# A change to a kernel

A Trainium2 kernel in raw Bass. Each change is traced through the code before it is run; then its result is given, and at the end why.

## The kernel

This version passes the check below.

~~~python
from contextlib import ExitStack
import numpy as np
import concourse.bass as bass
from concourse import mybir
P = 128
B = 2048
F = 40
D = 32
NS = 4
N = B // NS
NT = N // P
GS = P // D
NG = F // GS
OHG = 2
GG = NG - OHG
PV = 125
SLOT = 4
SPT = D // SLOT
STEPS = [(gs, gd) for gs in range(NG) for gd in range(gs + 1)]
ROW = [g * (g + 1) // 2 for g in range(NG + 1)]
OWN = [(3, 0, 0), (0, 1, 0), (0, 2, 0), (2, 3, 0), (1, 2, 1), (1, 3, 1)]
NJ = len(STEPS)
KT = (NJ + SPT - 1) // SPT
UNITS = [2 if gs != gd else 1 for gs, gd in STEPS]
UOFF = [sum(UNITS[:j]) for j in range(NJ + 1)]
NU = UOFF[-1]
LAST = NJ - 1
H1, H2 = 512, 256
RING = 3
PR = 4
WR = 5
WC = 4
NWC = (NJ + WC - 1) // WC
STAGES = 3
SR = 4
ZC = 3
OR = 5
DENSE = 16
SELW = D + (SPT - 1) * SLOT
ALU = mybir.AluOpType
ACT = mybir.ActivationFunctionType
F32, F32R, BF16, F16, I32 = (mybir.dt.float32, mybir.dt.float32r, mybir.dt.bfloat16, mybir.dt.float16,
                             mybir.dt.int32)
EARLY = 3
HOT_LEAD = 2
EARLY_TURN_AT = {2: 50}
def turn_at(s, j):
    table = FIRST_TURN_AT if is_first(s) else TURN_AT
    return next((g for g in table if table[g] == j), None)
def lookups_at(s, j, kts):
    spread = FIRST_LOOKUP_AT if is_first(s) else LOOKUP_AT
    return [(g, k) for g, (a, b) in enumerate(spread) for k in range(kts[g]) if a + k * (b - a) // kts[g] == j]
def is_first(s):
    return isinstance(s, int) and s == 0
def take_at(s, j):
    return next((g for g, (a, b) in enumerate(FIRST_LOOKUP_AT if is_first(s) else LOOKUP_AT) if b - 1 == j), None)
FIRST_TURN_AT = {3: 0, 4: 5, 5: 10, 6: 16, 7: 23, 8: 30, 9: 38}
TURN_AT = {3: 0, 4: 2, 5: 8, 6: 16, 7: 22, 8: 28, 9: 32}
FIRST_LOOKUP_AT = [(39, 45), (45, 50)]
LOOKUP_AT = [(33, 41), (44, 49)]
MOVE_AT = {0: 47, 1: 50}
SPLIT_AT = {c: 8 + 2 * (c - KT) for c in range(KT, NWC)}
MLP_AT = [(3, 8), (9, 16), (17, 22), (23, 28), (29, 32), (41, 43), (43, 44)]
MLP_K = [KT] * (H1 // P) + [H1 // P] * (H2 // P) + [H2 // P]
NM = len(MLP_K)
ZCOPY_AT = 29
def mlp_at(j):
    return [(t, k) for t, (a, b) in enumerate(MLP_AT) for k in range(MLP_K[t])
            if a + k * (b - a) // MLP_K[t] == j]
def ring_slot(u):
    return 1 if u == NU - 1 else u % RING
def unit_before(u):
    return next(v for v in range(u - 1, -NU, -1) if ring_slot(v % NU) == ring_slot(u))
def stack_slot(g):
    return (g - 1) % (SR - 1) if g else SR - 1
def row_before(g):
    return next((back, r) for back, rows in ((0, range(g - 1, -1, -1)), (1, range(NG - 1, -1, -1)))
                for r in rows if stack_slot(r) == stack_slot(g))
def z_tile_done(j):
    return j // SPT if j % SPT == SPT - 1 or j == NJ - 1 else None
def build(nc, vocab, ids_oh, ids_g, ctxT, w_pairs, w1, w2, vecs, consts, tables, scratch,
          w_parts, out):
    kts = [vocab[g * GS] // PV for g in range(OHG)]
    KTM = max(kts)
    OHSTEPS = sum(kts)
    assert all(v == kts[i // GS] * PV for i, v in enumerate(vocab[:OHG * GS]))
    with ExitStack() as ctx:
        def sb(name, shape, dt):
            return ctx.enter_context(nc.sbuf_tensor(name, shape, dt))
        def sem(name):
            return ctx.enter_context(nc.semaphore(name))
        ring = ctx.enter_context(nc.psum_tensor("ring", [P, RING, 2, N], F32))
        zbank = ctx.enter_context(nc.psum_tensor("zbank", [P, N], F32))
        misc = ctx.enter_context(nc.psum_tensor("misc", [P, N], F32))
        wst = sb("wst", [P, WR, GS, P], F32R)
        stack = sb("stack", [P, SR, GS, N], F32R)
        ehi = sb("ehi", [P, N], F32R)
        elo = sb("elo", [P, N], F32R)
        w1s = sb("w1s", [P, KT, H1], F32)
        w2s = sb("w2s", [P, H1 // P, H2], F32)
        vec = sb("vec", [P, 8], F32)
        con = sb("con", [P, consts.shape[1]], F32)
        enat = sb("enat", [P, GG, NT, P], F32)
        eT = sb("eT", [P, NG, N], F32)
        enext = sb("enext", [P, OHG, N], F32)
        idx = sb("idx", [P, GG, NT, GS], I32)
        idraw = sb("idraw", [P, OHG * GS * B // P], I32)
        idhalf = sb("idhalf", [P, OHG * GS * B // P], F16)
        idb = sb("idb", [P, OHG, GS, N], F16)
        hot = sb("hot", [P, OR, GS, N], BF16)
        tsplit = [sb(f"tsplit{g}", [P, 3, GS, kts[g], D], BF16) for g in range(OHG)]
        prod = sb("prod", [P, PR, 2, N], F32)
        zcur = sb("zcur", [P, ZC, N], F32)
        zprev = sb("zprev", [P, KT, N], F32)
        def taken_to(g):
            return enext[:, g] if g < OHG else eT[:, g]
        h1 = sb("h1", [P, H1 // P, N], F32)
        h2 = sb("h2", [P, H2 // P, N], F32)
        yrow = sb("yrow", [1, N], F32)
        dense = sb("dense", [DENSE, N], F32)
        def stage(g):
            return h1[:].rearrange("p k n -> p (k n)")[0:PV, (g % 2) * GS * KTM * D:(g % 2 + 1) * GS * KTM * D]\
                .rearrange("p (f k d) -> p f k d", f=GS, d=D)
        def rest(g):
            return h2[:].rearrange("p k n -> p (k n)")[0:PV, 0:GS * KTM * D].rearrange("p (f k d) -> p f k d", f=GS, d=D)
        def w_raw(c):
            return w1s[0:w_rows(c), c % KT]
        def w_part(c, part):
            return prod[0:w_rows(c), c, part] if c < PR else zprev[0:w_rows(c), part * STAGES + (c - PR) % STAGES]
        def w_rows(c):
            return min(WC, NJ - c * WC) * D
        sel = con[:, 0:SELW]
        dsel = con[0:DENSE, SELW:SELW + GS * D]
        c0 = SELW + GS * D
        vcol = [con[:, c0 + g * KTM:c0 + (g + 1) * KTM] for g in range(OHG)]
        ident = con[:, c0 + OHG * KTM:c0 + OHG * KTM + P]
        b1c, b2c, w3c = vec[:, 0:4], vec[:, 4:6], vec[:, 6:8]
        idraw_in = sem("idraw_in")
        idhalf_ready = sem("idhalf_ready")
        idhalf_out = sem("idhalf_out")
        con_in = sem("con_in")
        vec_in = sem("vec_in")
        wraw_in = [sem(f"wraw_in{c}") for c in range(NWC)]
        w_hi = sem("w_hi")
        w_lo = sem("w_lo")
        w_out = [sem(f"w_out{c}") for c in range(NWC)]
        w_in = [sem(f"w_in{i}") for i in range(WR)]
        elo_ready = sem("elo_ready")
        elo_stacked = sem("elo_stacked")
        stack_in = [sem(f"stack_in{i}") for i in range(SR)]
        w1_in = sem("w1_in")
        w2_in = sem("w2_in")
        table_in = [sem(f"table_in{g}") for g in range(OHG)]
        part_hi = sem("part_hi")
        part_rest = sem("part_rest")
        part_mid = sem("part_mid")
        part_lo = sem("part_lo")
        idb_in = [sem(f"idb_in{g}") for g in range(OHG)]
        idx_in = [sem(f"idx_in{g}") for g in range(GG)]
        gathered = [sem(f"gathered{g}") for g in range(GG)]
        dense_in = sem("dense_in")
        hot_ready = sem("hot_ready")
        hot_used = sem("hot_used")
        turned = sem("turned")
        mlp_ready = sem("mlp_ready")
        et_ready = sem("et_ready")
        et_moved = sem("et_moved")
        ehi_stacked = sem("ehi_stacked")
        mlp_ev = sem("mlp_ev")
        u_ready = sem("u_ready")
        multiplied = sem("multiplied")
        reduced = sem("reduced")
        z_ev = sem("z_ev")
        z_moved = sem("z_moved")
        y_stored = sem("y_stored")
        pool_passed = sem("pool_passed")
        pe_passed = sem("pe_passed")
        def last_dst(t):
            return ring[:, t % RING, 0] if t else misc[:]
        block = ctx.enter_context(nc.Block())
        def stacks(s, g):
            per_slice = sum(stack_slot(r) == stack_slot(g) for r in range(NG))
            return 32 * (s * per_slice + sum(stack_slot(r) == stack_slot(g) for r in range(g + 1)))
        def wait_apart(eng, s, value, passed):
            eng.wait_ge(s, value)
            eng.sem_inc(passed, 1)
        @block.sync
        def _(sp):
            def load_raw(c):
                sp.dma_start(w_raw(c), w_pairs[c * WC * D:c * WC * D + w_rows(c)]).then_inc(wraw_in[c], 16)
            def load_ids_broadcast(s):
                for g in range(OHG):
                    src = scratch.rearrange("(g f s n) -> s g f n", g=OHG, f=GS, s=NS)[s, g]
                    sp.dma_start(idb[:, g], src.partition_broadcast(P)).then_inc(idb_in[g], 16)
            def load_indices(s, g):
                sp.wait_ge(gathered[g - OHG], s * (16 * NT * GS))
                sp.dma_start(idx[:, g - OHG], ids_g[s, :, g - OHG]).then_inc(idx_in[g - OHG], 16)
            def build_stack(s, g):
                slot = stack_slot(g)
                sp.wait_ge(ehi_stacked, s * NG + g + 1)
                sp.dma_start(stack[D:2 * D, slot].bitcast(F32), stack[0:D, slot].bitcast(F32)).then_inc(stack_in[slot], 16)
                sp.wait_ge(elo_stacked, s * NG + g + 1)
                sp.dma_start(stack[3 * D:4 * D, slot].bitcast(F32), stack[2 * D:3 * D, slot].bitcast(F32)).then_inc(stack_in[slot], 16)
            def slice_loads(s, last=False):
                if not last:
                    sp.wait_ge(hot_ready, s * OHSTEPS + OHSTEPS)
                    load_ids_broadcast(s + 1)
                    load_indices(s + 1, OHG)
                if not is_first(s):
                    sp.wait_ge(reduced, s * NU)
                    sp.dma_start(dense[:], ctxT[s]).then_inc(dense_in, 16)
                for j in range(NJ):
                    if is_first(s):
                        for c in SPLIT_AT:
                            if SPLIT_AT[c] == j:
                                store_parts(c)
                    g = turn_at(s, j)
                    if g is not None:
                        build_stack(s, g)
                        if not last:
                            load_indices(s + 1, g)
                if is_first(s):
                    sp.wait_ge(w_lo, NWC)
                    sp.dma_start(w1s[:], w1).then_inc(w1_in, 16)
                    sp.dma_start(w2s[:], w2).then_inc(w2_in, 16)
                if not last:
                    for g in range(EARLY):
                        build_stack(s + 1, g)
            def store_parts(c):
                sp.wait_ge(w_lo, c + 1)
                for part in range(2):
                    n = w_rows(c) // D
                    sp.dma_start(w_parts[c * WC:c * WC + n, part], w_part(c, part)).then_inc(w_out[c], 16)
                if c + KT < NWC:
                    load_raw(c + KT)
            sp.dma_start(idraw[:], ids_oh).then_inc(idraw_in, 16)
            load_raw(0)
            load_raw(1)
            sp.wait_ge(idhalf_ready, 1)
            sp.dma_start(scratch.rearrange("(p n) -> p n", p=P), idhalf[:]).then_inc(idhalf_out, 16)
            sp.dma_start(idx[:, 0], ids_g[0, :, 0]).then_inc(idx_in[0], 16)
            sp.dma_start(con[:], consts).then_inc(con_in, 16)
            load_raw(2)
            load_raw(3)
            sp.wait_ge(idhalf_out, 16)
            load_ids_broadcast(0)
            for c in range(4, KT):
                load_raw(c)
            for c in range(KT):
                store_parts(c)
            sp.dma_start(dense[:], ctxT[0]).then_inc(dense_in, 16)
            for g in range(EARLY):
                build_stack(0, g)
            sp.dma_start(vec[:], vecs).then_inc(vec_in, 16)
            slice_loads(0)
            with sp.Fori(1, NS - 1) as s:
                slice_loads(s)
            slice_loads(NS - 1, last=True)
        @block.gpsimd
        def _(pool):
            def gather_slice(s):
                for g in range(GG):
                    pool.wait_ge(idx_in[g], s * 16 + 16)
                    if not is_first(s):
                        wait_apart(pool, turned, (s - 1) * GG + g + 1, pool_passed)
                    for f in range(GS):
                        for t in range(NT):
                            pool.indirect_dma_start(
                                out=enat[:, g, t, f * D:(f + 1) * D], out_offset=None,
                                in_=tables[(OHG + g) * GS + f],
                                in_offset=bass.IndirectOffsetOnAxis(ap=idx[:, g, t, f:f + 1], axis=0),
                            ).then_inc(gathered[g], 16)
            gather_slice(0)
            with pool.Fori(1, NS) as s:
                gather_slice(s)
        @block.vector
        def _(dve):
            def split_tables(g):
                dve.wait_ge(part_hi, g + 1)
                if g:
                    dve.wait_ge(part_lo, g)
                nc.vector.tensor_tensor(rest(g), stage(g), tsplit[g][0:PV, 0], ALU.subtract).then_inc(part_rest, 1)
                dve.wait_ge(part_mid, g + 1)
                nc.vector.tensor_tensor(tsplit[g][0:PV, 2], rest(g), tsplit[g][0:PV, 1],
                                        ALU.subtract).then_inc(part_lo, 1)
            def build_hot(s, g, k):
                n = sum(kts[:g]) + k
                if k == 0:
                    dve.wait_ge(idb_in[g], s * 16 + 16)
                if n >= OR:
                    dve.wait_ge(hot_used, s * OHSTEPS + (n - OR + 1))
                elif n == 0 and not is_first(s):
                    dve.wait_ge(hot_used, s * OHSTEPS)
                nc.vector.tensor_scalar(hot[0:PV, n % OR], idb[0:PV, g], vcol[g][0:PV, k:k + 1],
                                        None, ALU.is_equal).then_inc(hot_ready, 1)
            def split_w(c):
                dve.wait_ge(w_hi, c + 1)
                if c >= PR + STAGES:
                    dve.wait_ge(w_out[c - STAGES], 16 * 2)
                nc.vector.tensor_tensor(w_part(c, 1).bitcast(F32R), w_raw(c), w_part(c, 0),
                                        ALU.subtract).then_inc(w_lo, 1)
            def low_parts(s, g):
                dve.wait_ge(et_ready, s * NG + g + 1)
                if g or not is_first(s):
                    dve.wait_ge(elo_stacked, s * NG + g)
                nc.vector.tensor_tensor(elo[:], taken_to(g), ehi[:].bitcast(F32),
                                        ALU.subtract).then_inc(elo_ready, 1)
            def multiply(s, last=False):
                for j, (gs, gd) in enumerate(STEPS):
                    if not last:
                        for g, k in lookups_at(s, j + HOT_LEAD, kts):
                            build_hot(s + 1, g, k)
                    for u in range(UOFF[j], UOFF[j + 1]):
                        dve.wait_ge(u_ready, s * NU + u + 1)
                        if j in (0, 2):
                            dve.wait_ge(et_moved, s * OHG + gd + 1)
                        if u >= PR or not is_first(s):
                            dve.wait_ge(reduced, s * NU + (u - PR + 1))
                        elif u < PR:
                            dve.wait_ge(w_out[u], 16 * 2)
                        e_d = eT[:, gd:gd + 1, :].to_broadcast([P, 2, N])
                        nc.vector.tensor_tensor(prod[:, u % PR], ring[:, ring_slot(u)], e_d,
                                                ALU.mult).then_inc(multiplied, 1)
                        if u == UOFF[j + 1] - 1:
                            g = turn_at(s, j - 1)
                            if g is not None:
                                low_parts(s, g)
                            if not last:
                                for g in EARLY_TURN_AT:
                                    if EARLY_TURN_AT[g] == j - 1:
                                        low_parts(s + 1, g)
                                g = take_at(s, j - 1)
                                if g is not None:
                                    low_parts(s + 1, g)
                    if is_first(s):
                        for c in SPLIT_AT:
                            if SPLIT_AT[c] == j:
                                split_w(c)
            dve.wait_ge(idraw_in, 16)
            nc.vector.tensor_copy(idhalf[:], idraw[:]).then_inc(idhalf_ready, 1)
            for c in range(PR):
                split_w(c)
            for g in range(OHG):
                split_tables(g)
            dve.wait_ge(con_in, 16)
            for g in range(OHG):
                for k in range(kts[g]):
                    build_hot(0, g, k)
                if g == 0:
                    for c in range(PR, KT):
                        split_w(c)
            for g in range(EARLY):
                low_parts(0, g)
            multiply(0)
            with dve.Fori(1, NS - 1) as s:
                multiply(s)
            multiply(NS - 1, last=True)
        @block.scalar
        def _(act):
            def take_group(s, g):
                if g >= OHG and not is_first(s):
                    act.wait_ge(multiplied, (s - 1) * NU + UOFF[ROW[NG - 1] + g + 1])
                nc.scalar.activation(ehi[:], misc[:], ACT.Copy)
                nc.scalar.activation(taken_to(g), misc[:], ACT.Copy).then_inc(et_ready, 1)
                back, row = row_before(g)
                if not (back and is_first(s)):
                    act.wait_ge(u_ready, (s - back) * NU + UOFF[ROW[row + 1]])
                act.wait_ge(et_ready, s * NG + g + 1)
                for f in range(GS):
                    cp = nc.scalar.activation(stack[0:D, stack_slot(g), f], taken_to(g)[f * D:(f + 1) * D], ACT.Copy)
                cp.then_inc(ehi_stacked, 1)
                act.wait_ge(elo_ready, s * NG + g + 1)
                for f in range(GS):
                    cp = nc.scalar.activation(stack[2 * D:3 * D, stack_slot(g), f], elo[f * D:(f + 1) * D].bitcast(F32), ACT.Copy)
                cp.then_inc(elo_stacked, 1)
            def move_group(s, g):
                if not is_first(s):
                    act.wait_ge(multiplied, (s - 1) * NU + UOFF[ROW[NG - 1] + g + 1])
                nc.scalar.activation(eT[:, g], enext[:, g], ACT.Copy).then_inc(et_moved, 1)
            def load_w(s, j):
                if is_first(s):
                    act.wait_ge(w_out[j // WC], 16 * 2)
                act.dma_start(wst[:, j % WR].bitcast(F32), w_parts[j].partition_broadcast(2)).then_inc(w_in[j % WR], 16)
            def split_w(c):
                act.wait_ge(wraw_in[c], 16)
                if c >= PR + STAGES:
                    act.wait_ge(w_out[c - STAGES], 16 * 2)
                nc.scalar.activation(w_part(c, 0).bitcast(F32R), w_raw(c), ACT.Copy).then_inc(w_hi, 1)
            def take_z(s, k):
                dst = zcur[:, k] if k < ZC else zprev[:, k]
                nc.scalar.activation(dst, zbank[:], ACT.Copy).then_inc(z_ev, 1)
            def take_mlp(t, done, src):
                act.wait_ge(mlp_ready, done + t + 1)
                if t < H1 // P:
                    nc.scalar.activation(h1[:, t], src, ACT.Relu, bias=b1c[:, t:t + 1]).then_inc(mlp_ev, 1)
                elif t < NM - 1:
                    m = t - H1 // P
                    nc.scalar.activation(h2[:, m], src, ACT.Relu, bias=b2c[:, m:m + 1]).then_inc(mlp_ev, 1)
                else:
                    nc.scalar.activation(yrow[:], src[0:1], ACT.Copy).then_inc(mlp_ev, 1)
            def store_y(s):
                act.wait_ge(mlp_ev, s * NM + NM)
                act.dma_start(out[s], yrow[:]).then_inc(y_stored, 16)
            def slice_copies(s, last=False):
                if not is_first(s):
                    act.wait_ge(reduced, s * NU)
                    take_z(s - 1, KT - 1)
                for j in range(NJ):
                    if is_first(s):
                        for c in SPLIT_AT:
                            if SPLIT_AT[c] == j:
                                split_w(c)
                    if j + WR < NJ or not last:
                        act.wait_ge(u_ready, s * NU + UOFF[j + 1])
                        load_w(s + (j + WR) // NJ, (j + WR) % NJ)
                    k = z_tile_done(j - 1) if j else None
                    if k is not None:
                        act.wait_ge(reduced, s * NU + UOFF[j])
                        take_z(s, k)
                    g = turn_at(s, j)
                    if g is not None:
                        act.wait_ge(turned, s * GG + (g - OHG + 1))
                        take_group(s, g)
                    for g in EARLY_TURN_AT:
                        if EARLY_TURN_AT[g] == j and not last:
                            act.wait_ge(turned, (s + 1) * GG + (g - OHG + 1))
                            take_group(s + 1, g)
                    if not is_first(s):
                        for t, k in mlp_at(j):
                            if k == MLP_K[t] - 1:
                                take_mlp(t, (s - 1) * NM, misc[:])
                                if t == NM - 1:
                                    store_y(s - 1)
                    if j == ZCOPY_AT:
                        if is_first(s):
                            for c in range(NWC - STAGES, NWC):
                                act.wait_ge(w_out[c], 16 * 2)
                        act.wait_ge(z_ev, s * KT + ZC)
                        nc.scalar.activation(zprev[:, 0:ZC], zcur[:], ACT.Copy).then_inc(z_moved, 1)
                    g = take_at(s, j)
                    if g is not None and not last:
                        act.wait_ge(hot_used, (s + 1) * OHSTEPS + sum(kts[:g + 1]))
                        take_group(s + 1, g)
                    for g in MOVE_AT:
                        if MOVE_AT[g] == j and not last:
                            move_group(s + 1, g)
            for g in range(OHG):
                for f in range(GS):
                    act.dma_start(stage(g)[:, f], tables[g * GS + f].rearrange("(p k) d -> p k d", k=kts[g]))\
                       .then_inc(table_in[g], 16)
            for c in range(PR):
                split_w(c)
            for g in range(OHG):
                act.wait_ge(table_in[g], 16 * GS)
                nc.scalar.activation(tsplit[g][0:PV, 0], stage(g), ACT.Copy).then_inc(part_hi, 1)
                act.wait_ge(part_rest, g + 1)
                nc.scalar.activation(tsplit[g][0:PV, 1], rest(g), ACT.Copy).then_inc(part_mid, 1)
            for g in range(1, GG):
                act.dma_start(idx[:, g], ids_g[0, :, g]).then_inc(idx_in[g], 16)
            for c in range(PR, KT):
                split_w(c)
            for g in range(EARLY):
                if g < OHG:
                    act.wait_ge(hot_used, sum(kts[:g + 1]))
                else:
                    act.wait_ge(turned, g - OHG + 1)
                take_group(0, g)
                if g < OHG:
                    move_group(0, g)
                if g == 0:
                    for j in range(WR):
                        load_w(0, j)
            slice_copies(0)
            act.wait_ge(vec_in, 16)
            with act.Fori(1, NS - 1) as s:
                slice_copies(s)
            slice_copies(NS - 1, last=True)
            act.wait_ge(reduced, NS * NU)
            take_z(NS - 1, KT - 1)
            for t in range(NM):
                take_mlp(t, (NS - 1) * NM, last_dst(t))
            store_y(NS - 1)
            act.wait_ge(y_stored, NS * 16)
        @block.tensor
        def _(pe):
            def look_up(s, g, k):
                n = sum(kts[:g]) + k
                if k == 0 and is_first(s):
                    pe.wait_ge(part_lo, g + 1)
                pe.wait_ge(hot_ready, s * OHSTEPS + n + 1)
                for part in range(3):
                    for f in range(GS):
                        mm = nc.tensor.matmul(misc[f * D:(f + 1) * D], tsplit[g][0:PV, part, f, k],
                                              hot[0:PV, n % OR, f], start=(k == 0 and part == 0),
                                              stop=(k == kts[g] - 1 and part == 2))
                mm.then_inc(hot_used, 1)
            def turn(s, g):
                pe.wait_ge(gathered[g - OHG], s * (16 * NT * GS) + 16 * NT * GS)
                for t in range(NT):
                    mm = nc.tensor.transpose(misc[:, t * P:(t + 1) * P], enat[:, g - OHG, t], ident)
                mm.then_inc(turned, 1)
            def make_unit(s, u):
                j = next(i for i in range(NJ) if UOFF[i + 1] > u)
                gs, gd = STEPS[j]
                h = u - UOFF[j]
                if h == 0:
                    if gd == 0:
                        pe.wait_ge(stack_in[stack_slot(gs)], stacks(s, gs))
                    pe.wait_ge(w_in[j % WR], (s * (NJ // WR) + j // WR + 1) * 16)
                v = unit_before(u)
                if v >= 0 or not is_first(s):
                    pe.wait_ge(multiplied, s * NU + v + 1)
                if gs != gd:
                    parts = [(2 * h + i, i) for i in range(2)]
                else:
                    parts = [(a, i) for i in range(2) for a in sorted({a for a, d, half in OWN if half == i})]
                for n, (a, i) in enumerate(parts):
                    mm = nc.tensor.matmul(ring[:, ring_slot(u), i], wst[:, j % WR, a], stack[:, stack_slot(gs), a],
                                          start=(n == 0 or parts[n - 1][1] != i),
                                          stop=(n == len(parts) - 1 or parts[n + 1][1] != i))
                mm.then_inc(u_ready, 1)
            def reduce(s, j):
                gs, gd = STEPS[j]
                k, m = j // SPT, j % SPT
                pick = sel[:, SELW - D - m * SLOT:SELW - m * SLOT]
                if m == 0 and (k or not is_first(s)):
                    pe.wait_ge(z_ev, s * KT + k)
                in_tile = range(k * SPT, j)
                last = z_tile_done(j) is not None
                if last and k == KT - 1:
                    if is_first(s):
                        pe.wait_ge(dense_in, 16)
                    else:
                        wait_apart(pe, dense_in, s * 16 + 16, pe_passed)
                    for a in range(GS):
                        nc.tensor.matmul(zbank[a * D:(a + 1) * D], dsel[:, a * D:(a + 1) * D], dense[:],
                                         start=False, stop=(gs == gd and a >= 2), skip_group_check=True)
                u = UOFF[j]
                if gs != gd:
                    for h in range(2):
                        pe.wait_ge(multiplied, s * NU + u + h + 1)
                        for i in range(2):
                            a = 2 * h + i
                            fresh = m == 0 or (a >= 2 and all(STEPS[q][0] == STEPS[q][1] for q in in_tile))
                            mm = nc.tensor.matmul(zbank[a * D:(a + 1) * D], pick, prod[:, (u + h) % PR, i],
                                                  start=fresh, stop=last, skip_group_check=True)
                        mm.then_inc(reduced, 1)
                else:
                    pe.wait_ge(multiplied, s * NU + u + 1)
                    for i in range(2):
                        mm = nc.tensor.matmul(zbank[i * D:(i + 1) * D], pick, prod[:, u % PR, i],
                                              start=(m == 0), stop=last, skip_group_check=True)
                    mm.then_inc(reduced, 1)
            def mlp(s, t, k, dst):
                if t < H1 // P:
                    if t == 0 and k == 0:
                        pe.wait_ge(z_moved, s + 1)
                    if t == 0 and k >= ZC:
                        pe.wait_ge(z_ev, s * KT + k + 1)
                    w, x = w1s[:, k, t * P:(t + 1) * P], zprev[:, k]
                elif t < NM - 1:
                    if k == 0:
                        pe.wait_ge(mlp_ev, s * NM + H1 // P)
                    m = t - H1 // P
                    w, x = w2s[:, k, m * P:(m + 1) * P], h1[:, k]
                else:
                    if k == 0:
                        pe.wait_ge(mlp_ev, s * NM + NM - 1)
                    w, x, dst = w3c[:, k:k + 1], h2[:, k], dst[0:1]
                mm = nc.tensor.matmul(dst, w, x, start=(k == 0), stop=(k == MLP_K[t] - 1))
                if k == MLP_K[t] - 1:
                    mm.then_inc(mlp_ready, 1)
            def slice_steps(s, last=False):
                misc_free = (et_ready, s * NG + EARLY)
                for j in range(NJ):
                    if j < LAST:
                        make_unit(s, UOFF[j + 1])
                    elif not last:
                        make_unit(s + 1, 0)
                    if j:
                        reduce(s, j - 1)
                    elif not is_first(s):
                        reduce(s - 1, LAST)
                    if j < LAST and UNITS[j + 1] == 2:
                        make_unit(s, UOFF[j + 1] + 1)
                    g = turn_at(s, j)
                    if g is not None:
                        pe.wait_ge(*misc_free)
                        turn(s, g)
                        misc_free = (et_ready, s * NG + g + 1)
                    for g in EARLY_TURN_AT:
                        if EARLY_TURN_AT[g] == j and not last:
                            pe.wait_ge(*misc_free)
                            turn(s + 1, g)
                            misc_free = (et_ready, (s + 1) * NG + g + 1)
                    if not is_first(s):
                        for t, k in mlp_at(j):
                            if k == 0:
                                pe.wait_ge(*misc_free)
                                misc_free = (mlp_ev, (s - 1) * NM + t + 1)
                            mlp(s - 1, t, k, misc[:])
                    if not last:
                        for g, k in lookups_at(s, j, kts):
                            if k == 0:
                                pe.wait_ge(*misc_free)
                                misc_free = (et_ready, (s + 1) * NG + g + 1)
                            look_up(s + 1, g, k)
                    elif LAST - KT < j < LAST:
                        if j == LAST - KT + 1:
                            pe.wait_ge(*misc_free)
                        mlp(s, 0, j - (LAST - KT + 1), last_dst(0))
            pe.wait_ge(con_in, 16)
            for g in range(EARLY):
                if g:
                    pe.wait_ge(et_ready, g)
                if g < OHG:
                    for k in range(kts[g]):
                        look_up(0, g, k)
                else:
                    make_unit(0, 0)
                    turn(0, g)
            slice_steps(0)
            pe.wait_ge(w1_in, 16)
            pe.wait_ge(w2_in, 16)
            pe.wait_ge(vec_in, 16)
            with pe.Fori(1, NS - 1) as s:
                slice_steps(s)
            slice_steps(NS - 1, last=True)
            reduce(NS - 1, LAST)
            for t in range(NM):
                if t == 1:
                    pe.wait_ge(multiplied, NS * NU)
                if t > RING:
                    pe.wait_ge(mlp_ev, (NS - 1) * NM + t - RING + 1)
                for k in range(0 if t else KT - 1, MLP_K[t]):
                    mlp(NS - 1, t, k, last_dst(t))
def field_order(vocab):
    small = sorted((f for f in range(F) if vocab[f] % PV == 0), key=lambda f: (vocab[f], f))[:OHG * GS]
    return small + [f for f in range(F) if f not in small]
def pair_index(i, j):
    return i * (2 * F - i - 1) // 2 + (j - i - 1)
def lay_out_pairs(W, order):
    def mat(src, dst):
        return W[pair_index(src, dst)] if src < dst else W[pair_index(dst, src)].T
    pairs = np.zeros((NJ, D, GS, GS, D), W.dtype)
    for j, (gs, gd) in enumerate(STEPS):
        for a in range(GS):
            for b in range(GS):
                if gs != gd or any((a, b) == own[:2] for own in OWN):
                    pairs[j, :, a, b] = mat(order[gs * GS + a], order[gd * GS + b])
    return pairs.reshape(NJ * D, GS * P)
def top_rows(order):
    rows = np.zeros((P, KT), np.int64)
    for j, (gs, gd) in enumerate(STEPS):
        k, m = j // SPT, j % SPT
        for a in range(GS):
            for q in range(GS):
                if gs != gd:
                    pair = (order[gs * GS + a], order[gd * GS + q])
                elif any((q, a) == own[1:] for own in OWN):
                    source = next(own[0] for own in OWN if (q, a) == own[1:])
                    pair = (order[gs * GS + source], order[gs * GS + q])
                else:
                    continue
                rows[a * D + m * SLOT + q, k] = pair_index(min(pair), max(pair))
    for a in range(GS):
        for r in range(SLOT):
            rows[a * D + (SPT - 1) * SLOT + r, KT - 1] = F * (F - 1) // 2 + a * SLOT + r
    return rows
def constants(kts):
    KTM = max(kts)
    sel = np.zeros((P, SELW), np.float32)
    sel[np.arange(P), SELW - D + np.arange(P) // D] = 1
    dsel = np.zeros((P, GS * D), np.float32)
    for r in range(DENSE):
        dsel[r, (r // SLOT) * D + (SPT - 1) * SLOT + r % SLOT] = 1
    vcol = np.zeros((P, len(kts), KTM), np.float32)
    for g, k in enumerate(kts):
        vcol[:, g, :k] = np.arange(P)[:, None] * k + np.arange(k)
    return np.concatenate([sel, dsel, vcol.reshape(P, -1), np.eye(P, dtype=np.float32)], axis=1)
def kernel(dense_ctx, ids, W_top1, b_top1, W_top2, b_top2, W_top3, L0_rec_W, **tables):
    import numpy as _np
    import concourse.bacc as _bacc
    from concourse import mybir as _mybir
    from concourse.bass_utils import run_bass_kernel_spmd as _run
    tabs = [_np.asarray(tables[f"tbl_{f}"]) for f in range(F)]
    order = field_order([t.shape[0] for t in tabs])
    vocab = [tabs[f].shape[0] for f in order]
    kts = [vocab[g * GS] // PV for g in range(OHG)]
    idT = _np.asarray(ids).T[order]
    noh = OHG * GS
    w_pairs = lay_out_pairs(_np.asarray(L0_rec_W), order)
    arrays = {
        "ids_oh": idT[:noh].reshape(P, -1),
        "ids_g": idT[noh:].reshape(GG, GS, NS, NT, P).transpose(2, 4, 0, 3, 1),
        "ctxT": _np.asarray(dense_ctx).reshape(NS, N, DENSE).transpose(0, 2, 1),
        "w_pairs": w_pairs,
        "w1": _np.asarray(W_top1)[top_rows(order)],
        "w2": _np.asarray(W_top2).reshape(H1 // P, P, H2).transpose(1, 0, 2),
        "vecs": _np.concatenate([_np.asarray(x).reshape(-1, P).T for x in (b_top1, b_top2, W_top3)], axis=1),
        "consts": constants(kts),
    }
    for i, f in enumerate(order):
        arrays[f"table{i}"] = tabs[f]
    arrays = {k: _np.ascontiguousarray(v) for k, v in arrays.items()}
    nc = _bacc.Bacc("TRN2", target_bir_lowering=False, num_devices=1)
    ap = {k: nc.dram_tensor(k, v.shape, _mybir.dt.from_np(v.dtype), kind="ExternalInput").ap()
          for k, v in arrays.items()}
    scratch = nc.dram_tensor("scratch", (noh * B,), F16, kind="Internal").ap()
    w_parts = nc.dram_tensor("w_parts", (NJ, 2, D, GS * P), F32, kind="Internal").ap()
    out = nc.dram_tensor("y", (NS, 1, N), F32, kind="ExternalOutput").ap()
    build(nc, vocab, ap["ids_oh"], ap["ids_g"], ap["ctxT"], ap["w_pairs"], ap["w1"], ap["w2"], ap["vecs"],
          ap["consts"], [ap[f"table{i}"] for i in range(F)], scratch, w_parts, out)
    r = _run(nc, [arrays], core_ids=[0])
    return r.results[0]["y"].reshape(B, 1)
~~~

## The check

Each version is built for the chip and then run in the instruction-level simulator with its race detector on. The run must end, and the outputs must be finite and agree with the reference within bounds. A version can fail by a data race, a semaphore race, a deadlock, NaN or inf, wrong values, a read of memory that it has not written, or a refusal by the build. The simulator fills memory that was never written with NaN and refuses most reads of bytes that still belong to an earlier tile.

## Change 1, to the kernel above

~~~diff
--- before.py
+++ after.py
@@ -54,9 +54,15 @@
     return isinstance(s, int) and s == 0
 def take_at(s, j):
     return next((g for g, (a, b) in enumerate(FIRST_LOOKUP_AT if is_first(s) else LOOKUP_AT) if b - 1 == j), None)
+def nth(s, g):
+    steps = [(step, 0, group) for group, step in FIRST_TURN_AT.items()]
+    steps += [(step, 1, group) for group, step in EARLY_TURN_AT.items()]
+    steps += [(b - 1, 1, group) for group, (a, b) in enumerate(FIRST_LOOKUP_AT)]
+    order = [(slice_, group) for _, slice_, group in sorted(steps)]
+    return EARLY + order.index((s, g)) if isinstance(s, int) and (s, g) in order else s * NG + g
 FIRST_TURN_AT = {3: 0, 4: 5, 5: 10, 6: 16, 7: 23, 8: 30, 9: 38}
 TURN_AT = {3: 0, 4: 2, 5: 8, 6: 16, 7: 22, 8: 28, 9: 32}
-FIRST_LOOKUP_AT = [(39, 45), (45, 50)]
+FIRST_LOOKUP_AT = [(24, 30), (31, 36)]
 LOOKUP_AT = [(33, 41), (44, 49)]
 MOVE_AT = {0: 47, 1: 50}
 SPLIT_AT = {c: 8 + 2 * (c - KT) for c in range(KT, NWC)}
@@ -197,9 +203,9 @@
                 sp.dma_start(idx[:, g - OHG], ids_g[s, :, g - OHG]).then_inc(idx_in[g - OHG], 16)
             def build_stack(s, g):
                 slot = stack_slot(g)
-                sp.wait_ge(ehi_stacked, s * NG + g + 1)
+                sp.wait_ge(ehi_stacked, nth(s, g) + 1)
                 sp.dma_start(stack[D:2 * D, slot].bitcast(F32), stack[0:D, slot].bitcast(F32)).then_inc(stack_in[slot], 16)
-                sp.wait_ge(elo_stacked, s * NG + g + 1)
+                sp.wait_ge(elo_stacked, nth(s, g) + 1)
                 sp.dma_start(stack[3 * D:4 * D, slot].bitcast(F32), stack[2 * D:3 * D, slot].bitcast(F32)).then_inc(stack_in[slot], 16)
             def slice_loads(s, last=False):
                 if not last:
@@ -219,13 +225,16 @@
                         build_stack(s, g)
                         if not last:
                             load_indices(s + 1, g)
-                if is_first(s):
-                    sp.wait_ge(w_lo, NWC)
-                    sp.dma_start(w1s[:], w1).then_inc(w1_in, 16)
-                    sp.dma_start(w2s[:], w2).then_inc(w2_in, 16)
-                if not last:
-                    for g in range(EARLY):
+                    for g in EARLY_TURN_AT:
+                        if EARLY_TURN_AT[g] == j and not last:
+                            build_stack(s + 1, g)
+                    g = take_at(s, j)
+                    if g is not None and not last:
                         build_stack(s + 1, g)
+                    if is_first(s) and j == max(SPLIT_AT.values()):
+                        sp.wait_ge(w_lo, NWC)
+                        sp.dma_start(w1s[:], w1).then_inc(w1_in, 16)
+                        sp.dma_start(w2s[:], w2).then_inc(w2_in, 16)
             def store_parts(c):
                 sp.wait_ge(w_lo, c + 1)
                 for part in range(2):
@@ -300,9 +309,9 @@
                 nc.vector.tensor_tensor(w_part(c, 1).bitcast(F32R), w_raw(c), w_part(c, 0),
                                         ALU.subtract).then_inc(w_lo, 1)
             def low_parts(s, g):
-                dve.wait_ge(et_ready, s * NG + g + 1)
+                dve.wait_ge(et_ready, nth(s, g) + 1)
                 if g or not is_first(s):
-                    dve.wait_ge(elo_stacked, s * NG + g)
+                    dve.wait_ge(elo_stacked, nth(s, g))
                 nc.vector.tensor_tensor(elo[:], taken_to(g), ehi[:].bitcast(F32),
                                         ALU.subtract).then_inc(elo_ready, 1)
             def multiply(s, last=False):
@@ -365,11 +374,11 @@
                 back, row = row_before(g)
                 if not (back and is_first(s)):
                     act.wait_ge(u_ready, (s - back) * NU + UOFF[ROW[row + 1]])
-                act.wait_ge(et_ready, s * NG + g + 1)
+                act.wait_ge(et_ready, nth(s, g) + 1)
                 for f in range(GS):
                     cp = nc.scalar.activation(stack[0:D, stack_slot(g), f], taken_to(g)[f * D:(f + 1) * D], ACT.Copy)
                 cp.then_inc(ehi_stacked, 1)
-                act.wait_ge(elo_ready, s * NG + g + 1)
+                act.wait_ge(elo_ready, nth(s, g) + 1)
                 for f in range(GS):
                     cp = nc.scalar.activation(stack[2 * D:3 * D, stack_slot(g), f], elo[f * D:(f + 1) * D].bitcast(F32), ACT.Copy)
                 cp.then_inc(elo_stacked, 1)
@@ -587,12 +596,12 @@
                     if g is not None:
                         pe.wait_ge(*misc_free)
                         turn(s, g)
-                        misc_free = (et_ready, s * NG + g + 1)
+                        misc_free = (et_ready, nth(s, g) + 1)
                     for g in EARLY_TURN_AT:
                         if EARLY_TURN_AT[g] == j and not last:
                             pe.wait_ge(*misc_free)
                             turn(s + 1, g)
-                            misc_free = (et_ready, (s + 1) * NG + g + 1)
+                            misc_free = (et_ready, nth(s + 1, g) + 1)
                     if not is_first(s):
                         for t, k in mlp_at(j):
                             if k == 0:
@@ -603,7 +612,7 @@
                         for g, k in lookups_at(s, j, kts):
                             if k == 0:
                                 pe.wait_ge(*misc_free)
-                                misc_free = (et_ready, (s + 1) * NG + g + 1)
+                                misc_free = (et_ready, nth(s + 1, g) + 1)
                             look_up(s + 1, g, k)
                     elif LAST - KT < j < LAST:
                         if j == LAST - KT + 1:
~~~

### Trace

1. Hunks in order.
- `nth(s, g)` is new: it gives the ordinal of a group take, counted for slice 0 by sorting steps.
- `FIRST_LOOKUP_AT` moves from (39,45),(45,50) to (24,30),(31,36). It touches PSUM `misc`, `hot`, `enext`, `ehi`, `elo` and `stack`.
- `build_stack` waits on `ehi_stacked`/`elo_stacked` at `nth+1`.
- In `slice_loads`, next-slice builds move inside the step loop, and the `w1s`/`w2s` loads move to step `max(SPLIT_AT.values())`.
- `low_parts` waits on `et_ready` at `nth+1` and `elo_stacked` at `nth`.
- `take_group` waits on `et_ready` and `elo_ready` at `nth+1`.
- Three `misc_free` values on PE use `nth+1`.

2. `nth` by hand. The sorted tuples are (0,0,3), (5,0,4), (10,0,5), (16,0,6), (23,0,7), (29,1,0), (30,0,8), (35,1,1), (38,0,9), (50,1,2).
- The order is therefore (0,3)..(0,7) = 3..7, (1,0)=8, (0,8)=9, (1,1)=10, (0,9)=11, (1,2)=12.
- (0,0..2) are absent and give 0..2. (1,3) is absent and gives 13, the next number.
- A symbolic `s` takes `s * NG + g`. Loop slices take 9 at 32, then next-slice 0 at 40, 1 at 48 and 2 at 50, which is that formula's order. The ordinals have no gap or repeat.

3. Do the engines execute in that order?
- ACT per step runs turn, early turn, take. Slice 0 gives 7 at 23, (1,0) at 29, 8 at 30, (1,1) at 35, 9 at 38, (1,2) at 50.
- DVE handles the same events one step later.
- SP checks `turn_at`, `EARLY_TURN_AT`, `take_at` in the same order.
- All three match. The remaining literal, `misc_free = (et_ready, s * NG + EARLY)`, gives 3 for slice 0 and 13 for slice 1, and both are right.

4. Does `misc` get overwritten during a lookup accumulation?
- PE lookups of (1,0) lie in 24..29. The first waits `et_ready` ≥ 8 (take 7, after both ACT reads of `misc`).
- Turn 8 at 30 waits ≥ 9. Lookups of (1,1) in 31..35 wait ≥ 10. Turn 9 at 38 waits ≥ 11. Turn (1,2) at 50 waits ≥ 12.
- No turn falls inside 24..29 or 31..35, and slice 0 runs no `mlp`. The accumulation has the bank to itself, and the Trainium skill's rule that no other engine may touch a bank during a TensorE write is kept by those waits.

5. `ehi` and `elo` with the new interleaving.
- ACT rewrites `ehi` for take 8 only after take (1,0) passed `elo_ready` ≥ 9, which follows DVE's read.
- DVE rewrites `elo` for group 8 after `elo_stacked` ≥ 9, which follows ACT's copies. Closed.

6. `enext` and `eT`.
- Take (1,0) writes `enext[:,0]` at step 29. The slice-0 contents were read on ACT by take (0,0)'s stack copies and `move_group(0,0)`, which ACT's later `et_ready` waits cover, and by DVE before `elo_ready`, which ACT waited.
- `eT[:,0]`, still multiplied by slice 0, changes only at `MOVE_AT` 47 behind `multiplied` ≥ UOFF[46]. `eT[:,1]` moves at 50 behind UOFF[47]. The early result stays parked in `enext`.

7. Stack slots: group 0 is slot 3, groups 1,4,7 slot 0, groups 2,5,8 slot 1, groups 3,6,9 slot 2.
- (1,0) needs row 0 of slice 0 finished: `u_ready` ≥ UOFF[1].
- (1,1): `row_before(1)` is (1,7), so ACT waits UOFF[ROW[8]] = UOFF[36]. Row 7 is steps 28..35, so a take at 35 is as early as it can be without stalling on later units. ACT already waited UOFF[36] for `load_w`.
- (1,2) needs row 8, ending at step 44, and is taken at 50.
- Could slot 0's `stack_in` increments for (1,1) meet the wait for (0,7)? SP issues them after `ehi_stacked` ≥ 11, which follows PE's row 7 and thus PE's wait of 96. PE then waits 128 for (1,1). On slot 3 the counts are 32, then 64 after row 0. Both DMAs of a build must land to reach the full count, as the Trainium skill requires of DMA completion.

8. `hot` and `idb`.
- DVE builds slice 1's first hot at step 22 behind `idb_in[0]` ≥ 32. SP issues that load at the head of `slice_loads(0)` after `hot_ready` ≥ OHSTEPS, so old `idb` reads are finished.
- `n == 0` waits all slice-0 `hot_used`, and later `n` wait `n-4` uses.

9. Can the ring of five hots deadlock? `stage` fits in `h1` only for counts up to 8, so take 8 and 8.
- Group 0 steps are 24,24,25,26,27,27,28,29. Group 1 steps are 31,31,32,32,33,34,34,35.
- DVE step 25 builds n=5 for step 27 and needs lookup 0, at PE step 24. That needs take 7's `et_ready` and the hot that DVE built at step 22.
- DVE step 30 builds group 1 k=3 and needs group 0 k=6, at PE 28.
- DVE step 32 builds k=6 and needs group 1 k=1 at PE 31. That lookup waits take 8, which follows `elo_ready` ≥ 9 from DVE step 30, already past.
- DVE step 33 builds k=7 and needs k=2 at PE 32. No cycle appears.

10. Can ACT's stall in a take block PE?
- ACT at 29 waits DVE step 30, whose units PE makes at PE step 29 before its lookups. The `reduced` wait there reaches step 28, also reduced in PE step 29.
- ACT at 30 waits DVE step 31, whose units PE makes at PE step 30.
- ACT at 35 waits DVE step 36. Unit 36 needs stack group 8, built by SP at 30 after its (1,0) build, and `w_in` loaded at ACT 31. PE makes both units of 36 before the lookups of step 35.
- PE's `z_ev` wait at step 33 needs ACT step 32, reached after take 8. No cycle.

11. SP's earlier weight loads. KT=7 and NWC=14, so `SPLIT_AT` is 8..20 and the new step is 20.
- At 20 SP first runs `store_parts(13)`, then waits `w_lo` ≥ 14. DVE's last `split_w` is at its step 20, and each follows ACT's read through `w_hi`.
- All readers of `w_raw` (an alias of `w1s`) are finished, so the overwrite is ordered. `w2s` has no alias. PE still waits `w1_in`/`w2_in` before slice 1.
- SP's builds for steps 0..16 and their `load_indices` precede this wait as before, so none depends on it.

12. SP's later waits: the builds removed from the slice end reappear inside the loop at 29/35/50, or 40/48/50 in loop slices, with `not last` guards. Each waits for events the other engines reach without slice-end SP work. PE's `make_unit(s+1, 0)` at step 54 thus finds (s+1,0) already issued. In slice 1 SP's `reduced` wait for `dense` still follows these builds.

13. Weighing: the riskiest new access is ACT's write of stack slot 0 for (1,1) while slice 0 still runs. It closes with `act.wait_ge(u_ready, (s - back) * NU + UOFF[ROW[row + 1]])` at UOFF[36]. The renumbering is consistent across ACT, DVE, PE and SP, and no race, cycle or value error was found. The forecast is a pass.

Verdict before the run: it passes the check (chance of passing: 91 in 100).

### Result

The version passed the check.

## Why change 1 passed

A near version deadlocked:

~~~text
DeadlockException: Deadlock detected!
simulate(): machine quiescent with 13 timeline(s) still parked — deadlock:
  Core 0: ACT waits for an instruction of its own.
  The program has branches, so an instruction said to be still to come may never run.
  Core 0: ACT is stuck at I-2895 (Activation, kernel.py:379): et_ready (Sem177) is 9 and must be >= 10. ACT I-2909 (Activation, kernel.py:373) would add 1, but comes 11 instructions after this wait, on the same engine; 20 more instructions would add to it.
  Core 0: PL is stuck at I-1095 (RegisterAlu, just before kernel.py:277): idx_in6 (Sem162) is 16 and must be >= 32. SP I-177 (DMACopy, kernel.py:203) would add 1
~~~

From that version to this one:

~~~diff
--- before.py
+++ after.py
@@ -56,9 +56,9 @@
     return next((g for g, (a, b) in enumerate(FIRST_LOOKUP_AT if is_first(s) else LOOKUP_AT) if b - 1 == j), None)
 def nth(s, g):
-    if isinstance(s, int) and (s, g) == (0, NG - 1):
-        return NG - 1 + OHG
-    if isinstance(s, int) and s == 1 and g < OHG:
-        return NG - 1 + g
-    return s * NG + g
+    steps = [(step, 0, group) for group, step in FIRST_TURN_AT.items()]
+    steps += [(step, 1, group) for group, step in EARLY_TURN_AT.items()]
+    steps += [(b - 1, 1, group) for group, (a, b) in enumerate(FIRST_LOOKUP_AT)]
+    order = [(slice_, group) for _, slice_, group in sorted(steps)]
+    return EARLY + order.index((s, g)) if isinstance(s, int) and (s, g) in order else s * NG + g
 FIRST_TURN_AT = {3: 0, 4: 5, 5: 10, 6: 16, 7: 23, 8: 30, 9: 38}
 TURN_AT = {3: 0, 4: 2, 5: 8, 6: 16, 7: 22, 8: 28, 9: 32}
~~~

The change moves slice 1's group 0 take to step 29, before slice 0's group 8 take at step 30, so numbering by `s * NG + g` no longer matches the order in which the engines act. Every wait on `et_ready`, `elo_ready`, `ehi_stacked` and `elo_stacked` counts takes, so it needs the ordinal of execution. The rule comes from the code: `nth` sorts the step tables and gives (1,0)=8, (0,8)=9, (1,1)=10, (0,9)=11, (1,2)=12, which is the order of ACT, DVE, SP and PE.

The near version gave (1,0)=9 by `return NG - 1 + g` and (0,8)=8 by the default. When ACT took (1,0), its own `.then_inc(et_ready, 1)` made the count 9 (takes 0 to 7 plus this one), and `act.wait_ge(et_ready, nth(s, g) + 1)` asked for 10. The message shows "et_ready (Sem177) is 9 and must be >= 10", with the next increment later on ACT, behind its own wait. Pool's parked `idx_in6` is likely a consequence: SP stands at `build_stack(s + 1, g)` for (1,0) and never reaches the step 30 index load for group 8. The sorted order removes that wait for a future increment.

On a chip. No chip run of this version is shown, and a pass in the simulator leaves that open.

The trace in hindsight. The forecast was right. Step 2 decided it, by computing the ordinals, and step 3 by matching them to each engine's step order. Step 8 says "later `n` wait `n-4` uses"; that holds only from n = 5, since n = 1 to 4 take neither branch of `build_hot` and rely on the wait at n = 0. Its conclusion stands. Step 9 assumed eight lookups per group, because the table sizes are not printed; the pass covers the sizes actually run. The clean run settles the ring and stall orders of steps 9 and 10 on the simulator.

To carry over. When a change reorders events that a cumulative semaphore counts, recompute each wait's ordinal from the actual issue order on every engine. Check in particular that no engine waits for an increment that comes later in its own stream.
